# A change to a kernel

A Trainium2 kernel in raw Bass. Each change is traced through the code before it is run; then its result is given, and at the end why.

## The inputs

From the reference program:

~~~python
kernel_name = 'mk_sandwich_d2_jaxref_r4_6c1d9b'
~~~

The reference program's inputs, by name, type and shape:

~~~text
L0_attn_x: float32 [4, 1024, 256]
L0_attn_qkv_w: float32 [768, 256]
L0_attn_qkv_b: float32 [768]
L0_attn_out_w: float32 [256, 256]
L0_attn_out_b: float32 [256]
L0_ffn_W1: float32 [1024, 256]
L0_ffn_b1: float32 [1024]
L0_ffn_W2: float32 [256, 1024]
L0_ffn_b2: float32 [256]
L1_attn_Wq: float32 [1024, 256]
L1_attn_Wk: float32 [1024, 256]
L1_attn_Wv: float32 [1024, 256]
L1_attn_Wo: float32 [256, 1024]
L1_attn_Wg: float32 [1024, 256]
L1_attn_Wog: float32 [1024, 256]
L1_attn_Wd: float32 [16, 256]
L1_attn_bd: float32 [16]
L1_attn_norm_w: float32 [1024]
L1_ffn_gate_W: float32 [256, 8]
L1_ffn_W1: float32 [8, 256, 128]
L1_ffn_b1: float32 [8, 128]
L1_ffn_W2: float32 [8, 128, 256]
L1_ffn_b2: float32 [8, 256]
L1_ffn_Ws1: float32 [256, 128]
L1_ffn_bs1: float32 [128]
L1_ffn_Ws2: float32 [128, 256]
L1_ffn_bs2: float32 [256]
L1_ffn_route_scale: float32 []
~~~

## The kernel

This version passes the check below. Parts that the changes do not touch are left out, as marked.

~~~python
from contextlib import ExitStack
import numpy as np
import concourse.bass as bass
from concourse import mybir
F32 = mybir.dt.float32
F32R = mybir.dt.float32r
BF16 = mybir.dt.bfloat16
ALU = mybir.AluOpType
ACT = mybir.ActivationFunctionType
AX = mybir.AxisListType
P = 128
BATCH, SEQ, D = 4, 1024, 256
TOKENS = BATCH * SEQ
ST = 512
NT = ST // P
NST = TOKENS // ST
KD = D // P
LN_EPS = 1e-5
AH, AD = 16, 16
# ... lines 20 to 22 left out
KT = SEQ // P
QH = SEQ // ST
VW = 32
# ... lines 26 to 33 left out
GH, GD = 16, 64
HID = GH * GD
J = HID // P
RMS_EPS = float(np.finfo(np.float32).eps)
NE, EH = 8, 128
# ... lines 39 to 58 left out
def over_supertiles(eng, body):
    body(0, 0, False)
    body(1, 1, False)
    with eng.Fori(1, NST // 2 - 1) as k:
        body(2 * k, 0, False)
        body(2 * k + 1, 1, False)
    body(NST - 2, 0, False)
    body(NST - 1, 1, True)
def first(i, n):
    return isinstance(i, int) and i < n
def wait_past(eng, sem, value):
    if not isinstance(value, int) or value > 0:
        eng.wait_ge(sem, value)
def tokens(x):
    return x.rearrange("(i n p) c -> i p n c", p=P, n=NT)
def row(x):
    return x.rearrange("(a c) -> a c", a=1).to_broadcast([P, x.shape[0]])
# ... lines 76 to 101 left out
        last = nc.tensor.transpose(ps[:, n * P:(n + 1) * P], src[:, n, k * P:(k + 1) * P], ident[:, :])
# ... lines 103 to 116 left out
    def sb(self, name, shape, dt=F32):
        return self.ctx.enter_context(self.nc.sbuf_tensor(f"{self.name}_sb_{name}", shape, dt))
    def ps(self, name, shape, dt=F32):
        return self.ctx.enter_context(self.nc.psum_tensor(f"{self.name}_ps_{name}", shape, dt))
    def sem(self, name):
        self.taken.append(self.nc.alloc_semaphore(f"{self.name}_{name}"))
        return self.taken[-1]
# ... lines 124 to 130 left out
        ident = m.sb("ident", [P, P])
# ... lines 132 to 138 left out
        part, part_out = stacks.part, stacks.part_out
# ... lines 140 to 143 left out
        ident_in, w_in, b_ready, x_in = m.sem("ident_in"), m.sem("w_in"), m.sem("b_in"), m.sems("x_in", 2)
# ... lines 145 to 152 left out
        PASSES = ((whi, xhi), (whi, xlo), (wlo, xhi))
# ... lines 154 to 166 left out
            def body(i, u, last):
                if isinstance(i, int) and i == NST - 2:
                    stacks.load_first(sp, 0, 0, True)
                if last:
                    stacks.load_second(sp, 0, 0)
                if not (isinstance(i, int) and i >= NST - 2):
                    sp.wait_ge(xn_ready, NT * (i + 1))
                    sp.dma_start(xin[:, u, :, :], xv[i + 2]).then_inc(x_in[u], 16)
                for mt in range(4):
                    sp.wait_ge(lo_ready, 4 * i + mt + 1)
                    sp.dma_start(parts[mt // 2, i, 2 * (mt % 2):2 * (mt % 2) + 2].rearrange("g p c t -> (g p) c t"),
                                 part[:, u, mt, :, :].bitcast(F32)).then_inc(part_out[u], 16)
# ... lines 179 to 213 left out
            def body(i, u, last):
                if not last:
                    stats_of_x(i + 1, 1 - u)
                for mt in range(2):
                    low_part(i, u, mt)
                if not last:
                    normalize_x(i + 1, 1 - u)
                for mt in range(2, 4):
                    low_part(i, u, mt)
                if not last:
                    take_turned(i + 1, 1 - u)
                if first(i, 1):
                    dve.wait_ge(va_set, 2)
                for pair in range(2):
                    take_values(i, u, pair)
# ... lines 229 to 272 left out
            def body(i, u, last):
                for mt in range(4):
                    act.wait_ge(qk_done, 4 * i + mt + 1)
                    if mt == 0 and not first(i, 2):
                        act.wait_ge(part_out[u], 32 * (i - u))
                    nc.scalar.activation(part[:, u, mt, 0, :], psQ[:, mt, :], ACT.Identity,
                                         bias=b_in[:, mt:mt + 1]).then_inc(hi_ready, 1)
                if not last:
                    take_turned(i + 1, 1 - u)
# ... lines 282 to 286 left out
            def body(i, u, last):
                if not last:
                    inverse_root(nc, pool, rs, half, ln_step, LN * (i + 2), rs_ready)
                if first(i, 1):
                    pool.wait_ge(xn_ready, 2 * NT)
                    nc.gpsimd.memset(va[:, :, :, 0:1], 1.0).then_inc(va_set, 1)
                    nc.gpsimd.memset(stacks.v[:, :, AH * VC:], 0.0).then_inc(va_set, 1)
                    pool.wait_ge(va_set, 2)
                    stacks.minus(nc.gpsimd, 0)
                    pool.wait_ge(stacks.minus_set[0], 2)
# ... lines 297 to 305 left out
        self.part = m.sb("part", [P, 2, 4, 2, ST], F32R)
# ... lines 307 to 339 left out
    def sb(self, name, shape, dt=F32):
        t = self.nc.alloc_sbuf_tensor_at(f"{self.name}_sb_{name}", shape, dt, offset=self.at)
        self.at += 4 * int(np.prod(shape[1:]))
        self.at += -self.at % 32
        assert self.at <= self.end, (name, self.at, self.end)
        return t
# ... lines 346 to 350 left out
        part = Area(nc, "ffn", stacks.part_at, stacks.part_at + 32 * kb)
# ... lines 352 to 361 left out
        self.wo, self.b_o, self.b_y = part.sb("wo", [P, KD, D]), part.sb("b_o", [P, D]), part.sb("b_y", [P, D])
# ... lines 363 to 367 left out
        self.ones, self.ident = beside.sb("ones", [P, P]), ident
# ... lines 369 to 388 left out
        self.first_in, self.const_in, self.w_in = m.sem("first_in"), m.sem("const_in"), m.sems("w_in", 2)
        self.x_in, self.a_in = m.sem("x_in"), m.sems("a_in", 2)
        self.sums_ready, self.summed = m.sem("sums_ready"), m.sem("summed")
# ... lines 392 to 402 left out
def phase_attention_ffn(nc, stacks, dens, att_t, x, wo_t, bo, w1_t, b1_cols, w2_t, b2, ident_d, x_out):
    with ExitStack() as ctx:
# ... lines 405 to 407 left out
        ident = m.sb("ident", [P, P])
# ... lines 409 to 417 left out
        psS, psO = psSO[:, 0:3, :], psSO[:, 3, :]
# ... lines 419 to 421 left out
        N_FIRST, N_CONST = 16 * 2, 16 * 2
# ... lines 423 to 664 left out
            def body(b, g, last):
                for qh in range(QH):
                    start = isinstance(b, int) and b == 0 and g == 0 and qh == 0
                    nxt = unit_after(b, g, qh)
                    nxt2 = unit_after(*nxt)
                    if not (last and qh == 1):
                        maxima(*nxt, range(AHEAD, TILES))
                    if not start and not (last and qh == 1):
                        reciprocal(unit(b, g, qh) - 1, 1 - qh)
                    if not last:
                        maxima(*nxt2, range(AHEAD))
# ... lines 676 to 949 left out
            def body(b, g, last):
                for qh in range(QH):
                    u = unit(b, g, qh)
                    start = isinstance(b, int) and b == 0 and g == 0 and qh == 0
                    final = last and qh == 1
                    for s in range(KT):
                        if s == TURN_AT and not final:
                            copy_rows(u + 1, (HG * s + 1) % 3)
                        for i in range(HG):
                            exponentials(u, s, i, not final)
                            if s == LAG - 1 and i == HG - 1 and not start:
                                copy_outputs(u - 1, 1 - qh)
# ... lines 962 to 1026 left out
            def body(b, g, last):
                for qh in range(QH):
                    start = isinstance(b, int) and b == 0 and g == 0 and qh == 0
                    if not (last and qh == 1):
                        split_maxima(*unit_after(b, g, qh))
                    if last and qh == 1:
                        norm_of_projected(0)
                        roots(f_.rs2, f_.stats2, 0, f_.rs2_ready)
                        norm_of_projected(1)
                    if not start:
                        normalize(*unit_before(b, g, qh))
                    if last and qh == 1:
                        roots(f_.rs2, f_.stats2, 1, f_.rs2_ready)
# ... lines 1040 to 1054 left out
def phase_experts(nc, x, gate_w, w1, b1_cols, w2, b2, ws1, bs1_col, ws2, bs2, route_scale, ident_d, gate_rows, x_out):
# ... lines 1056 to 1058 left out
    with ExitStack() as ctx:
# ... lines 1060 to 1069 left out
        ident = m.sb("ident", [P, P])
# ... lines 1071 to 1090 left out
        psX = (psT, psG)
        ident_in, const_in, w_in, x_in = m.sem("ident_in"), m.sem("const_in"), m.sems("w_in", 2), m.sems("x_in", 4)
# ... lines 1093 to 1102 left out
        N_CONST = 16 * 8
# ... lines 1104 to 1241 left out
            def low(n, w, hi, lo):
                dve.wait_ge(w_hi_ready, n + 1)
                shape = "p k e h -> p (k e h)" if n == 0 else "p e h -> p (e h)"
                everything = (slice(None),) * len(w.shape)
                nc.vector.tensor_tensor(lo[everything].rearrange(shape), w[everything].rearrange(shape),
                                        hi[everything].rearrange(shape), ALU.subtract).then_inc(w_lo_ready, 1)
# ... lines 1248 to 1450 left out
        def _(pool):
            def low(c):
                pool.wait_ge(hhi_ready, c + 1)
                if c > 3:
                    pool.wait_ge(y_done, c - 3)
                nc.gpsimd.tensor_tensor(hlo[:, c % 4, :], h[:, c % 4, :], hhi[:, c % 4, :], ALU.subtract).then_inc(hlo_ready, 1)
# ... lines 1457 to 1467 left out
            for i in range(NST):
                for k in range(E):
                    low(E * i + k)
# ... lines 1471 to 1473 left out
                        norm_of_x(i + 2)
# ... lines 1475 to 1497 stand in the diff
        xn = m.sb("xn", [P, NT, D])
        xhi, xlo = m.sb("xhi", [P, 2, KD, ST], F32R), m.sb("xlo", [P, 2, KD, ST], F32R)
        st, mv, rs = m.sb("st", [P, NT, 6]), m.sb("mv", [P, NT, 2]), m.sb("rs", [P, 2, NT])
# ... lines 1501 to 1509 stand in the diff
        kT = m.sb("kT", [P, J, P])
# ... lines 1511 to 1517 stand in the diff
        psX = m.ps("psX", [P, 4, P])
        psW = m.ps("psW", [P, ST])
        psX_flat = psX[:, :, :].rearrange("p j t -> p (j t)")
        psX_kv = psX_flat.rearrange("p (j d) -> p j d", d=GD)
        ident_in, const_in, w_in, x_in = m.sem("ident_in"), m.sem("const_in"), m.sem("w_in"), m.sems("x_in", 2)
        stage_in, w_hi_ready, w_lo_ready, xlo_ready = m.sems("stage_in", 2), m.sem("w_hi_ready"), m.sem("w_lo_ready"), m.sem("xlo_ready")
        const_set, wo_scaled, wd_hi_ready, wd_ready = m.sem("const_set"), m.sem("wo_scaled"), m.sem("wd_hi"), m.sem("wd_ready")
        stats, rs_ready, xn_ready, turned, xT_ready = (m.sem(s) for s in ("stats", "rs_ready", "xn_ready", "turned", "xT_ready"))
# ... lines 1526 to 1532 stand in the diff
        g_done, sig_ready, k_done, kg_ready, v_done, v_ready = (
            m.sem(s) for s in ("g_done", "sig_ready", "k_done", "kg_ready", "v_done", "v_ready"))
        kt_done, kt_ready, kw_ready = m.sem("kt_done"), m.sem("kt_ready"), m.sem("kw_ready")
        qe_ready, a_done, ad_ready = m.sem("qe_ready"), m.sem("a_done"), m.sem("ad_ready")
        s_done, o_done, yT_ready, osq_ready, osum_ready = (
            m.sem(s) for s in ("s_done", "o_done", "yT_ready", "osq_ready", "osum_ready"))
        kv_done, decayed, state_ready, state_zero = (m.sem(s) for s in ("kv_done", "decayed", "state_ready", "state_zero"))
        out_done, square_ready, rs3_ready, y_ready = (m.sem(s) for s in ("out_done", "square_ready", "rs3_ready", "y_ready"))
# ... lines 1541 to 1551 stand in the diff
        def _(sp):
            sp.dma_start(xin[:, 0, :, :], xv[0]).then_inc(x_in[0], 16)
            sp.dma_start(ident[:, :], ident_d).then_inc(ident_in, 16)
# ... lines 1555 to 1571 stand in the diff
                sp.dma_start(decay_rows[u].rearrange("n h t -> h n t"), rows[0:GH, :, :]).then_inc(rows_out, 16)
                sp.wait_ge(e_row_ready, i + 1)
                for odd in range(2):
                    sp.dma_start(decay_exp[u, :, odd].rearrange("n j t -> j n t"),
                                 rows[32 + odd:32 + GH:2, :, :]).then_inc(rows_out, 16)
                sp.wait_ge(rows_out, ROWS_OUT * (i + 1))
# ... lines 1578 to 1591 left out
            def slot(i, u, n, last):
# ... lines 1593 to 1597 left out
                if n == 0 and not first(i, 1):
# ... lines 1599 to 1601 left out
                        sp.dma_start(xin[:, 1 - u, :, :], xv[i + 1]).then_inc(x_in[1 - u], 16)
# ... lines 1603 to 1609 stand in the diff
        @block.tensor
        def _(pe):
# ... lines 1612 to 1647 left out
            def out_project(c):
                pe.wait_ge(yT_ready, 2 * c + 2)
                wait_past(pe, y_ready, c)
                for j in range(J):
                    pe.matmul(psW[:, 0:D], yT[:, j, :], wo[:, j, :], start=(j == 0), stop=(j == J - 1))
                pe.wait_ge(osum_ready, c + 1)
# ... lines 1654 to 1689 stand in the diff
                    j = 4 * g + jj
                    mm = pe.transpose(psX[:, jj, :], kg[:, n % 2, j * P:(j + 1) * P], ident[:, :])
                mm.then_inc(kt_done, 1)
            def half_supertile(i, u, hf, c, turning):
                base = J * i + PAIRS * hf
                def pair(jp, w, done):
                    cols = slice(hf * HALF, (hf + 1) * HALF)
                    for j in (2 * jp, 2 * jp + 1):
                        for k in range(KD):
                            for p, (part, xp) in enumerate(PASSES):
                                mm = pe.matmul(psP[:, jp % 2, (j % 2) * HALF:(j % 2 + 1) * HALF],
# ... lines 1701 to 1719 left out
            def slot(i, u, n, last):
# ... lines 1721 to 1724 left out
                def scores(g):
# ... lines 1726 to 1729 left out
                    for jj in range(4):
                        for odd in range(2):
                            r = slice(GD * odd, GD * (odd + 1))
                            mm = pe.matmul(psA[:, odd, jj, :], kT[r, 4 * g + jj, :], q[r, 4 * g + jj, t],
                                           start=True, stop=True)
                    mm.then_inc(a_done, 1)
                def from_state():
# ... lines 1737 to 1739 left out
# ... lines 1740 to 1756 stand in the diff
                    pe.wait_ge(kw_ready, c + 1)
# ... lines 1758 to 1766 stand in the diff
                        r = slice(GD * (h % 2), GD * (h % 2 + 1))
                        mm = pe.matmul(psX_kv[r, h // 2, :], kg[:, n % 2, h * GD:(h + 1) * GD],
                                       v[:, n % 2, h * GD:(h + 1) * GD], start=True, stop=True)
# ... lines 1770 to 1777 stand in the diff
# ... lines 1778 to 1780 left out
                if n % 2:
# ... lines 1782 to 1788 stand in the diff
                    keys_turned(nxt[0], nxt[2], 0)
                for g in range(2):
                    from_chunk(g)
# ... lines 1792 to 1800 left out
            pe.wait_ge(wd_ready, 1)
# ... lines 1802 to 1805 left out
# ... lines 1806 to 1815 stand in the diff
# ... lines 1816 to 1818 left out
            pe.wait_ge(const_set, 1)
            pe.wait_ge(wo_scaled, 2)
            half_supertile(0, 0, 0, None, False)
# ... lines 1822 to 1828 stand in the diff
            def take_turned(i, u, k):
                act.wait_ge(turned, KD * i + k + 1)
                nc.scalar.copy(xhi[:, u, k, :], psX_flat).then_inc(xT_ready, 1)
# ... lines 1832 to 1845 left out
            def decay_exps(i, u, n, g):
                c = NC * i + n
                act.wait_ge(masked_ready, 2 * c + g + 1)
                act.wait_ge(neg_g_ready, i + 1)
                for h in range(8 * g, 8 * g + 8):
                    done = nc.scalar.activation(dm[:, n % 2, h, :], dm[:, n % 2, h, :], ACT.Exp,
                                                bias=neg_g[:, u, n, h:h + 1])
# ... lines 1853 to 1873 stand in the diff
                wait_past(act, a_done, 2 * c if hf or not first(i, 1) else 0)
                wait_past(act, qe_ready, 2 * c if hf or not first(i, 1) else 0)
# ... lines 1876 to 1888 left out
            def slot(i, u, n, last):
                c = NC * i + n
                ahead = not (last and n == NC - 1)
                ni, nu, nn = after_slot(i, u, n)
                if ahead:
                    sigmoid(ni, nn, 0)
                    if n % 2 == 0:
                        decay_exps(ni, nu, nn, 0)
# ... lines 1897 to 1906 stand in the diff
                    keys_taken(ni, nn, 1)
                for g in range(2):
                    act.wait_ge(yT_ready, 2 * c + g + 1)
                    if g == 0:
                        wait_past(act, osum_ready, c if n or not first(i, 1) else 0)
                    nc.scalar.activation(osq[:, 4 * g:4 * g + 4, :], psO[:, g, :, :], ACT.Square).then_inc(osq_ready, 1)
                    if ahead:
                        take_values(ni, nn, g)
# ... lines 1915 to 1935 stand in the diff
# ... lines 1936 to 1938 left out
# ... lines 1939 to 1945 stand in the diff
# ... lines 1946 to 1979 left out
            def normalize_y(i):
# ... lines 1981 to 2008 stand in the diff
                if g == 0:
                    dve.wait_ge(eg_in[n % 2], 32 * (2 * i + n // 2 + 1))
                    wait_past(dve, s_done, c if n or not first(i, 1) else 0)
                dve.wait_ge(q_ready, J * i + PAIRS * (n // 2) + 2 * g + 2)
                nc.vector.tensor_tensor(qe[:, js, :], q[:, js, (n % 2) * P:(n % 2 + 1) * P], eg[:, n % 2, js, :],
                                        ALU.mult).then_inc(qe_ready, 1)
            def slot(i, u, n, last):
                c = NC * i + n
                ahead = not (last and n == NC - 1)
                ni, nu, nn = after_slot(i, u, n)
                past = n or not first(i, 1)
                def weighted(g):
                    dve.wait_ge(a_done, 2 * c + g + 1)
                    dve.wait_ge(dm_ready, 2 * c + g + 1)
                    for odd in range(2):
                        hs = slice(8 * g + odd, 8 * g + 8, 2)
                        nc.vector.tensor_tensor(dm[:, n % 2, hs, :], psA[:, odd, :, :], dm[:, n % 2, hs, :],
                                                ALU.mult).then_inc(ad_ready, 1)
# ... lines 2027 to 2036 stand in the diff
                    if g == 0:
                        if n % 2 == 0:
                            dve.wait_ge(og_ready, J * i + PAIRS * (n // 2 + 1))
                        wait_past(dve, out_done, c if past else 0)
                    nc.vector.scalar_tensor_tensor(yT[:, js, :], og[:, js, (n % 2) * P:(n % 2 + 1) * P], 1.0, psO[:, g, :, :],
                                                   ALU.add, ALU.mult).then_inc(yT_ready, 1)
                if n % 2 == 0 and past:
                    mean_square(c - 1)
# ... lines 2045 to 2052 stand in the diff
                    take_out(c - 1, (n - 1) % NC, i if n else i - 1)
# ... lines 2054 to 2060 stand in the diff
                    for g in range(2):
                        queries_decayed(ni, nn, g)
# ... lines 2063 to 2087 left out
            def low(n, w):
                dve.wait_ge(w_hi_ready, n + 1)
# ... lines 2090 to 2095 stand in the diff
            for n, w in enumerate((wg, wk)):
# ... lines 2097 to 2119 stand in the diff
            normalize_y(NST - 1)
        @block.gpsimd
        def _(pool):
# ... lines 2123 to 2146 left out
            def slot(i, u, n, last):
                c = NC * i + n
                ahead = not (last and n == NC - 1)
                ni, nu, nn = after_slot(i, u, n)
                if n % 2 == 0:
                    for g in range(2):
# ... lines 2153 to 2159 stand in the diff
                if n == 0 and not first(i, 1):
# ... lines 2161 to 2168 left out
                if ahead:
                    weigh_keys(ni, nu, nn)
                if n == NC - 1 and u == 1 and not last:
                    clear_state(i + 1)
            minus_half(nc, pool, half, half_set)
# ... lines 2174 to 2180 stand in the diff
            pool.wait_ge(wo_scaled, 1)
            nc.gpsimd.tensor_scalar(wo[:, :, :], wo[:, :, :], 0.5, None, ALU.mult).then_inc(wo_scaled, 1)
            for g in range(2):
                mask(0, 0, g)
            weigh_keys(0, 0, 0)
# ... lines 2186 to 2199 stand in the diff
    dens, att_t = scratch("sums", [QH, HG * ST]), scratch("attended", [NST, NG * P, ST])
# ... lines 2201 to 2212 stand in the diff
def kernel(**inputs):
    import concourse.bacc as bacc
    from concourse.bass_utils import run_bass_kernel_spmd
    a = {name: np.asarray(v) for name, v in inputs.items()}
    l0a, l0f, l1a, l1f = "L0_attn_", "L0_ffn_", "L1_attn_", "L1_ffn_"
    def columns(v):
# ... lines 2219 to 2259 left out
~~~

## The check

Each version is built for the chip and then run in the instruction-level simulator with its race detector on. The run must end, and the outputs must be finite and agree with the reference within bounds. A version can fail by a data race, a semaphore race, a deadlock, NaN or inf, wrong values, a read of memory that it has not written, or a refusal by the build. The simulator fills memory that was never written with NaN and refuses most reads of bytes that still belong to an earlier tile.

## Change 1, to the kernel above

~~~diff
--- before.py
+++ after.py
@@ -1475,23 +1475,21 @@
             norm_of_y(NST - 1)
 HALF = ST // 2
 NC = NT
+HEADS = 96 + GH
 MASKED = -1.0e30
 def gla_constants():
     s, t = np.arange(P)[:, None], np.arange(P)[None, :]
     return {
-        "up_to": (s <= t).astype(np.float32),
-        "after": (s > t).astype(np.float32),
         "masked": np.where(s > t, np.float32(MASKED), np.float32(0)).astype(np.float32),
     }
-def phase_gla(nc, x, wq_t, wk_t, wv_t, wg_t, wog_t, wo_t, wd_t, bd, norm_cols, ident_d, const, decay_rows, decay_exp,
+def phase_gla(nc, x, wq_t, wk_t, wv_t, wg_t, wog_t, wo_t, wd_t, bd, norm_cols, ident_d, masked_d, decay_rows, decay_exp,
               x_out):
     with ExitStack() as ctx:
         m = Place(nc, ctx, "gla")
         wg, wk, wv, wq, wog = (m.sb(s, [P, 2, KD, HID], F32R) for s in ("wg", "wk", "wv", "wq", "wog"))
-        wo, wd, wd_parts = m.sb("wo", [P, J, D]), m.sb("wd", [P, KD, GH]), m.sb("wd_parts", [P, 2, KD, GH], F32R)
-        b_d, norm_w = m.sb("b_d", [P, GH]), m.sb("norm_w", [P, J])
-        ident, up_to, after = m.sb("ident", [P, P]), m.sb("up_to", [P, P]), m.sb("after", [P, P])
-        masked = m.sb("masked", [P, P])
+        wo, wd, wd_parts = m.sb("wo", [P, J, D]), m.sb("wd", [P, KD, GH]), m.sb("wd_parts", [P, 2, KD, P], F32R)
+        b_d, norm_w = m.sb("b_d", [HEADS, 1]), m.sb("norm_w", [P, J])
+        ident, masked = m.sb("ident", [P, P]), m.sb("masked", [P, P])
         ones = m.sb("ones", [P, 1])
         half, half_set = m.sb("half", [P, NT]), m.sem("half_set")
         xin = m.sb("xin", [P, 2, NT, D])
@@ -1501,9 +1499,9 @@
         st2, mv2, rs2 = m.sb("st2", [P, NT, 6]), m.sb("mv2", [P, NT, 2]), m.sb("rs2", [P, 2, NT])
         rs3 = m.sb("rs3", [P, 2, 1])
         y = m.sb("y", [P, NT, D])
-        z, zabs, sp_t = (m.sb(s, [P, NC, GH]) for s in ("z", "zabs", "softplus"))
+        z, chunk_sum = m.sb("z", [HEADS, NC, P]), m.sb("chunk_sum", [HEADS, NC, 1])
         neg_g, to_end = m.sb("neg_g", [P, 2, NC, GH]), m.sb("to_end", [P, 2, NC, GH])
-        rows = m.sb("rows", [32 + GH, NC, P])
+        rows = m.sb("rows", [HEADS, NC, P])
         q, og = m.sb("q", [P, J, HALF]), m.sb("og", [P, J, HALF])
         sg = m.sb("sg", [P, 2, ST])
         kg, v = m.sb("kg", [P, 2, HID]), m.sb("v", [P, 2, HID])
@@ -1511,7 +1509,7 @@
         eg, qe, osq = m.sb("eg", [P, 2, J, P]), m.sb("qe", [P, J, P]), m.sb("osq", [P, J, P])
         dm = m.sb("dm", [P, 2, GH, P])
         yT, osum = m.sb("yT", [P, J, P]), m.sb("osum", [P, P])
-        state = m.sb("state", [P, J, P])
+        state = m.sb("state", [P, J, GD])
         psP = m.ps("psP", [P, 2, ST])
         psA = m.ps("psA", [P, 2, 4, P])
         psO = m.ps("psO", [P, 2, 4, P])
@@ -1526,7 +1524,8 @@
         stats2, rs2_ready, yn_ready = m.sem("stats2"), m.sem("rs2_ready"), m.sem("yn_ready")
         z_done, z_ready, soft, sp_ready = m.sem("z_done"), m.sem("z_ready"), m.sem("soft"), m.sem("sp_ready")
         cols_done, neg_g_ready, to_end_ready = m.sem("cols_done"), m.sem("neg_g_ready"), m.sem("to_end_ready")
-        rows_done, g_row_ready, e_row_ready, rows_out = (m.sem(s) for s in ("rows_done", "g_row_ready", "e_row_ready", "rows_out"))
+        summed, g_row_ready, e_row_ready, rows_out = (m.sem(s) for s in ("summed", "g_row_ready", "e_row_ready", "rows_out"))
+        left_ready, bias_set, wd_clear = m.sem("left_ready"), m.sem("bias_set"), m.sem("wd_clear")
         dm_in, eg_in = m.sems("dm_in", 2), m.sems("eg_in", 2)
         masked_ready, dm_ready = m.sem("masked_ready"), m.sem("dm_ready")
         q_done, q_ready, og_done, og_ready = (m.sem(s) for s in ("q_done", "q_ready", "og_done", "og_ready"))
@@ -1541,11 +1540,21 @@
         xo_ready, x_outd = m.sem("xo_ready"), m.sem("x_out")
         xv, ov = tokens(x), tokens(x_out)
         stages = (q, og)
-        N_CONST = 16 * 5
+        N_CONST = 16 * (4 + 1 + 4)
+        N_W = 16 * (1 + 4)
+        N_STAGE = (16, 16, 32, 32, 32 + 16 * 4 * KD)
         PAIRS = J // 2
+        COLS = HEADS - 64
         PASSES = ((0, xhi), (0, xlo), (1, xhi))
         ROWS_OUT = 16 * 3
+        wd_again = wd[:, :, :].rearrange("p k (a h) -> p k a h", a=1).to_broadcast([P, KD, P // 32, GH])
+        def wd_heads(part):
+            return wd_parts[:, part, :, :].rearrange("p k (r h) -> p k r h", h=32)[:, :, :, 0:GH]
+        columns = psX_flat[:, 0:NC * COLS].rearrange("p (n c) -> p n c", c=COLS)
         block = ctx.enter_context(nc.Block())
+        def each_supertile(eng, body):
+            for i in range(NST):
+                body(i, i % 2, i == NST - 1)
         def after_slot(i, u, n):
             return (i, u, n + 1) if n < NC - 1 else (i + 1, 1 - u, 0)
         @block.sync
@@ -1555,17 +1564,30 @@
             for n, d in enumerate((wg_t, wk_t, wv_t, wq_t, wog_t)):
                 if n >= 2:
                     sp.wait_ge(w_lo_ready, n - 1)
-                sp.dma_start(stages[n % 2][:, :, :].rearrange("p j t -> p (j t)").rearrange("p (k o) -> p k o", k=KD),
-                             d.rearrange("(k p) o -> p k o", p=P)).then_inc(stage_in[n % 2], 16)
+                stage = stages[n % 2][:, :, :].rearrange("p j t -> p (j t)").rearrange("p (k o) -> p k o", k=KD)
+                if n < 4:
+                    sp.dma_start(stage, d.rearrange("(k p) o -> p k o", p=P)).then_inc(stage_in[n % 2], 16)
+                else:
+                    for k in range(KD):
+                        for half_p in range(2):
+                            for odd in range(2):
+                                sp.dma_start(stage[:, k].rearrange("p (m c) -> p m c", c=GD)[:, J * odd + half_p:J * (odd + 1):2],
+                                             d[k * P:(k + 1) * P].rearrange("p (h j b c) -> p h j b c", h=2, b=2, c=GD)
+                                             [:, half_p, :, odd]).then_inc(stage_in[n % 2], 16)
                 if n != 1:
                     continue
-                for w, dd in ((wd, wd_t), (wo, wo_t)):
-                    sp.dma_start(w[:, :, :], dd.rearrange("(k p) o -> p k o", p=P)).then_inc(w_in, 16)
-                sp.dma_start(b_d[:, :], row(bd)).then_inc(const_in, 16)
-                sp.dma_start(up_to[:, :], const["up_to"]).then_inc(const_in, 16)
-                sp.dma_start(after[:, :], const["after"]).then_inc(const_in, 16)
-                sp.dma_start(masked[:, :], const["masked"]).then_inc(const_in, 16)
-                sp.dma_start(norm_w[:, :], norm_cols).then_inc(const_in, 16)
+                sp.dma_start(wd[:, :, :], wd_t.rearrange("(k p) o -> p k o", p=P)).then_inc(w_in, 16)
+                sp.wait_ge(bias_set, 1)
+                for r in range(0, HEADS, 32):
+                    sp.dma_start(b_d[r:r + GH, :], bd.rearrange("(h a) -> h a", a=1)).then_inc(const_in, 16)
+                sp.dma_start(masked[:, :], masked_d).then_inc(const_in, 16)
+                for half_p in range(2):
+                    for odd in range(2):
+                        to = slice(GD * half_p, GD * (half_p + 1)), slice(4 * odd, 4 * (odd + 1))
+                        sp.dma_start(wo[to[0], to[1], :], wo_t.rearrange("(h j b c) o -> h b c j o", h=2, b=2, c=GD)
+                                     [half_p, odd]).then_inc(w_in, 16)
+                        sp.dma_start(norm_w[to[0], to[1]],
+                                     norm_cols[GD * odd:GD * (odd + 1), 4 * half_p:4 * (half_p + 1)]).then_inc(const_in, 16)
             sp.dma_start(xin[:, 1, :, :], xv[1]).then_inc(x_in[1], 16)
             def rows_to_dram(i, u):
                 sp.wait_ge(g_row_ready, i + 1)
@@ -1603,7 +1625,7 @@
             def body(i, u, last):
                 for n in range(NC):
                     slot(i, u, n, last)
-            over_supertiles(sp, body)
+            each_supertile(sp, body)
             sp.wait_ge(xo_ready, NST)
             sp.dma_start(ov[NST - 1], y[:, :, :]).then_inc(x_outd, 16)
             sp.wait_ge(x_outd, 16 * NST)
@@ -1654,36 +1676,28 @@
                 pe.matmul(psW[:, D:D + 1], osum[:, :], ones[:, :], start=True, stop=True).then_inc(out_done, 1)
             def decay_inputs(i, u):
                 pe.wait_ge(xlo_ready, KD * (i + 1))
-                for n in range(NC):
-                    for k in range(KD):
-                        for p, (part, xp) in enumerate(PASSES):
-                            mm = pe.matmul(psX[:, 0, n * GH:(n + 1) * GH], xp[:, u, k, n * P:(n + 1) * P],
-                                           wd_parts[:, part, k, :], start=(k == 0 and p == 0),
-                                           stop=(k == KD - 1 and p == 2))
+                for k in range(KD):
+                    for p, (part, xp) in enumerate(PASSES):
+                        mm = pe.matmul(psX_flat, wd_parts[:, part, k, :], xp[:, u, k, :], start=(k == 0 and p == 0),
+                                       stop=(k == KD - 1 and p == 2))
                 mm.then_inc(z_done, 1)
             def decay_columns(i):
-                pe.wait_ge(sp_ready, i + 1)
-                wait_past(pe, kt_ready, 0 if first(i, 1) else 2 * (NC * (i - 1) + 3) + 2)
-                all_sp = sp_t[:, :, :].rearrange("p n h -> p (n h)")
-                pe.matmul(psX[:, 0, 0:NC * GH], up_to[:, :], all_sp, start=True, stop=True)
-                pe.matmul(psX[:, 0, NC * GH:2 * NC * GH], after[:, :], all_sp, start=True, stop=True).then_inc(cols_done, 1)
-            def decay_rows_of(i):
+                pe.wait_ge(left_ready, i + 1)
                 if not first(i, 1):
                     pe.wait_ge(state_ready, NC * i)
                 else:
-                    pe.wait_ge(neg_g_ready, 1)
-                    pe.wait_ge(to_end_ready, 1)
+                    pe.wait_ge(z_ready, 1)
                 for n in range(NC):
-                    mm = pe.matmul(psX[0:GH, n, :], sp_t[:, n, :], up_to[:, :], start=True, stop=True)
-                mm.then_inc(rows_done, 1)
+                    mm = pe.transpose(columns[:, n, :], rows[64:HEADS, n, :], ident[64:HEADS, 64:HEADS])
+                mm.then_inc(cols_done, 1)
             def keys_turned(i, n, g):
                 c = NC * i + n
                 pe.wait_ge(kg_ready, 2 * c + g + 1)
                 if g:
                     pe.wait_ge(kt_ready, 2 * c + 1)
                 elif n == 0:
-                    pe.wait_ge(g_row_ready, i + 1)
-                    pe.wait_ge(e_row_ready, i + 1)
+                    pe.wait_ge(neg_g_ready, i + 1)
+                    pe.wait_ge(to_end_ready, i + 1)
                 else:
                     pe.wait_ge(state_ready, c)
                 for jj in range(4):
@@ -1740,17 +1754,21 @@
                     else:
                         pe.wait_ge(state_ready, c)
                     wait_past(pe, osq_ready, 2 * c if n or not first(i, 1) else 0)
-                    for j in range(J):
-                        mm = pe.matmul(psO[:, j // 4, j % 4, :], state[:, j, :], qe[:, j, :], start=(j % 4 == 0),
-                                       stop=False, skip_group_check=True)
+                    for jj in range(4):
+                        for half_p in range(2):
+                            for odd in range(2):
+                                r, j = slice(GD * odd, GD * (odd + 1)), 4 * half_p + jj
+                                mm = pe.matmul(psO[GD * half_p:GD * (half_p + 1), odd, jj, :], state[r, j, :], qe[r, j, :],
+                                               start=(jj == 0), stop=False, skip_group_check=True)
                     mm.then_inc(s_done, 1)
-                def from_chunk(g):
-                    pe.wait_ge(ad_ready, 2 * (2 * c + g) + 2)
-                    pe.wait_ge(v_ready, 2 * c + g + 1)
+                def from_chunk(odd):
+                    if odd == 0:
+                        pe.wait_ge(ad_ready, 2 * (2 * c + 1) + 2)
+                        pe.wait_ge(v_ready, 2 * c + 2)
                     for jj in range(4):
-                        for odd in range(2):
-                            h = 2 * (4 * g + jj) + odd
-                            mm = pe.matmul(psO[GD * odd:GD * (odd + 1), g, jj, :], v[:, n % 2, h * GD:(h + 1) * GD],
+                        for half_p in range(2):
+                            h = 2 * (4 * half_p + jj) + odd
+                            mm = pe.matmul(psO[GD * half_p:GD * (half_p + 1), odd, jj, :], v[:, n % 2, h * GD:(h + 1) * GD],
                                            dm[:, n % 2, h, :], start=False, stop=True, skip_group_check=True)
                     mm.then_inc(o_done, 1)
                 def update():
@@ -1758,9 +1776,6 @@
                     pe.wait_ge(v_ready, 2 * c + 2)
                     if n == 2 and not last:
                         pe.wait_ge(z_ready, 2 * (i + 1) + 1)
-                    elif n == 3 and not last:
-                        pe.wait_ge(neg_g_ready, i + 2)
-                        pe.wait_ge(to_end_ready, i + 2)
                     else:
                         pe.wait_ge(kt_ready, 2 * c + 2)
                     for h in range(GH):
@@ -1770,8 +1785,6 @@
                     mm.then_inc(kv_done, 1)
                 scores(0)
                 from_state()
-                if n == 3 and not last:
-                    decay_columns(i + 1)
                 if n == 2 and not last:
                     decay_inputs(i + 1, 1 - u)
                 if ahead:
@@ -1782,7 +1795,7 @@
                     out_project(c - 1)
                 scores(1)
                 if n == 3 and not last:
-                    decay_rows_of(i + 1)
+                    decay_columns(i + 1)
                 if ahead:
                     gate(*nxt, 1)
                     key(*nxt, 1)
@@ -1806,10 +1819,7 @@
             key(0, 0, 0, 0)
             gate(0, 0, 0, 1)
             key(0, 0, 0, 1)
-            pe.wait_ge(const_in, N_CONST)
-            pe.wait_ge(z_ready, 1)
             decay_columns(0)
-            decay_rows_of(0)
             pe.wait_ge(w_lo_ready, 3)
             values(0, 0, 0, 0)
             keys_turned(0, 0, 0)
@@ -1822,7 +1832,7 @@
             def body(i, u, last):
                 for n in range(NC):
                     slot(i, u, n, last)
-            over_supertiles(pe, body)
+            each_supertile(pe, body)
             out_project(NC * NST - 1)
         @block.scalar
         def _(act):
@@ -1853,21 +1863,18 @@
                 done.then_inc(dm_ready, 1)
             def softplus(i):
                 act.wait_ge(z_ready, 2 * i + 2)
-                nc.scalar.activation(zabs[:, :, :], zabs[:, :, :], ACT.Exp, scale=-1.0).then_inc(soft, 1)
+                nc.scalar.activation(rows[:, :, :], rows[:, :, :], ACT.Exp, scale=-1.0).then_inc(soft, 1)
                 act.wait_ge(soft, 2 * i + 1)
-                nc.scalar.activation(zabs[:, :, :], zabs[:, :, :], ACT.Ln, bias=1.0).then_inc(soft, 1)
+                nc.scalar.activation(rows[:, :, :], rows[:, :, :], ACT.Ln, bias=1.0).then_inc(soft, 1)
             def take_columns(i, u):
                 act.wait_ge(cols_done, i + 1)
                 act.wait_ge(neg_g_ready, i + 1)
                 if not first(i, 2):
                     act.wait_ge(kw_ready, NC * (i - 1))
-                nc.scalar.activation(to_end[:, u, :, :].rearrange("p n h -> p (n h)"), psX[:, 0, NC * GH:2 * NC * GH],
-                                     ACT.Exp, scale=-1.0).then_inc(to_end_ready, 1)
+                nc.scalar.activation(to_end[:, u, :, :], columns[:, :, 32:COLS], ACT.Exp).then_inc(to_end_ready, 1)
             def take_rows(i):
-                act.wait_ge(rows_done, i + 1)
                 act.wait_ge(g_row_ready, i + 1)
-                wait_past(act, rows_out, 0 if first(i, 1) else ROWS_OUT * i)
-                nc.scalar.activation(rows[32:32 + GH, :, :], psX[0:GH, :, :], ACT.Exp, scale=-1.0).then_inc(e_row_ready, 1)
+                nc.scalar.activation(rows[32:32 + GH, :, :], rows[32:32 + GH, :, :], ACT.Exp).then_inc(e_row_ready, 1)
             def half_supertile(i, u, hf, turning):
                 base = J * i + PAIRS * hf
                 c = NC * i + 2 * hf
@@ -1897,10 +1904,10 @@
                     if n == 2 and not last:
                         softplus(i + 1)
                     if n == 3:
-                        take_columns(ni, nu)
+                        take_rows(ni)
                     sigmoid(ni, nn, 1)
                     if n == 3:
-                        take_rows(ni)
+                        take_columns(ni, nu)
                     keys_taken(ni, nn, 0)
                     if n % 2 == 0:
                         decay_exps(ni, nu, nn, 1)
@@ -1915,21 +1922,22 @@
                 if n % 2 and ahead:
                     half_supertile(ni, nu, nn // 2, n == 1 and not last)
             def high(n, w):
-                act.wait_ge(stage_in[n % 2], 16 * (n // 2 + 1))
+                act.wait_ge(stage_in[n % 2], N_STAGE[n])
                 nc.scalar.copy(w[:, 0, :, :].rearrange("p k o -> p (k o)"),
                                stages[n % 2][:, :, :].rearrange("p j t -> p (j t)")).then_inc(w_hi_ready, 1)
             for n, w in enumerate((wg, wk)):
                 high(n, w)
                 take_turned(0, 0, n)
-            act.wait_ge(w_in, 32)
-            nc.scalar.copy(wd_parts[:, 0, :, :], wd[:, :, :]).then_inc(wd_hi_ready, 1)
+            act.wait_ge(w_in, N_W)
+            act.wait_ge(wd_clear, 1)
+            nc.scalar.copy(wd_heads(0), wd_again).then_inc(wd_hi_ready, 1)
             for h in range(2):
                 sigmoid(0, 0, h)
             softplus(0)
             high(2, wv)
-            take_columns(0, 0)
             take_rows(0)
             high(3, wq)
+            take_columns(0, 0)
             for g in range(2):
                 take_values(0, 0, g)
                 keys_taken(0, 0, g)
@@ -1939,7 +1947,7 @@
             def body(i, u, last):
                 for n in range(NC):
                     slot(i, u, n, last)
-            over_supertiles(act, body)
+            each_supertile(act, body)
         @block.vector
         def _(dve):
             s, s2 = Steps(LN), Steps(LN)
@@ -1981,28 +1989,32 @@
                 normalize_with(nc, dve, y, y, mv2, rs2, rs2_ready, i + 1, yn_ready)
             def decay_logits(i):
                 dve.wait_ge(z_done, i + 1)
-                nc.vector.tensor_tensor(z[:, :, :], psX[:, 0, 0:NC * GH].rearrange("p (n h) -> p n h", h=GH),
-                                        b_d[:, :].rearrange("p (n h) -> p n h", n=1).to_broadcast([P, NC, GH]),
-                                        ALU.add).then_inc(z_ready, 1)
+                nc.vector.tensor_scalar(z[:, :, :], psX[0:HEADS, :, :], b_d[:, 0:1], None, ALU.add).then_inc(z_ready, 1)
                 dve.wait_ge(z_ready, 2 * i + 1)
-                nc.vector.scalar_tensor_tensor(zabs[:, :, :], z[:, :, :], -1.0, z[:, :, :], ALU.mult,
+                if not first(i, 1):
+                    dve.wait_ge(rows_out, ROWS_OUT * i)
+                    dve.wait_ge(cols_done, i)
+                nc.vector.scalar_tensor_tensor(rows[:, :, :], z[:, :, :], -1.0, z[:, :, :], ALU.mult,
                                                ALU.max).then_inc(z_ready, 1)
             def decays(i):
                 dve.wait_ge(soft, 2 * i + 2)
-                if not first(i, 1):
-                    dve.wait_ge(rows_done, i)
-                nc.vector.scalar_tensor_tensor(sp_t[:, :, :], z[:, :, :], 0.0, zabs[:, :, :], ALU.max,
-                                               ALU.add).then_inc(sp_ready, 1)
+                dve.wait_ge(const_set, 1)
+                nc.vector.scalar_tensor_tensor(z[:, :, :], z[:, :, :], 0.0, rows[:, :, :], ALU.max, ALU.add).then_inc(sp_ready, 1)
+                dve.wait_ge(sp_ready, i + 1)
+                for n in range(NC):
+                    done = nc.vector.tensor_tensor_scan(rows[:, n, :], ones[0:HEADS, :].to_broadcast([HEADS, P]), z[:, n, :],
+                                                        0.0, ALU.mult, ALU.subtract)
+                done.then_inc(g_row_ready, 1)
+                dve.wait_ge(g_row_ready, i + 1)
+                nc.vector.tensor_copy(chunk_sum[96:HEADS, :, :], rows[96:HEADS, :, P - 1:P]).then_inc(summed, 1)
+                dve.wait_ge(summed, i + 1)
+                nc.vector.tensor_tensor(rows[96:HEADS, :, :], chunk_sum[96:HEADS, :, :].to_broadcast([GH, NC, P]),
+                                        rows[96:HEADS, :, :], ALU.subtract).then_inc(left_ready, 1)
             def take_columns(i, u):
                 dve.wait_ge(cols_done, i + 1)
                 if not first(i, 2):
                     dve.wait_ge(dm_ready, 2 * NC * (i - 1))
-                nc.vector.tensor_copy(neg_g[:, u, :, :].rearrange("p n h -> p (n h)"),
-                                      psX[:, 0, 0:NC * GH]).then_inc(neg_g_ready, 1)
-            def take_rows(i):
-                dve.wait_ge(rows_done, i + 1)
-                wait_past(dve, rows_out, 0 if first(i, 1) else ROWS_OUT * i)
-                nc.vector.tensor_scalar(rows[0:GH, :, :], psX[0:GH, :, :], -1.0, None, ALU.mult).then_inc(g_row_ready, 1)
+                nc.vector.tensor_scalar(neg_g[:, u, :, :], columns[:, :, 0:GH], -1.0, None, ALU.mult).then_inc(neg_g_ready, 1)
             def queries_decayed(i, n, g):
                 c = NC * i + n
                 js = slice(4 * g, 4 * g + 4)
@@ -2027,10 +2039,7 @@
                 def update():
                     dve.wait_ge(kv_done, c + 1)
                     dve.wait_ge(decayed, c + 1)
-                    for odd in range(2):
-                        r = slice(GD * odd, GD * (odd + 1))
-                        last_add = nc.vector.tensor_tensor(state[r, :, r], psX_kv[r, :, :], state[r, :, r], ALU.add)
-                    last_add.then_inc(state_ready, 1)
+                    nc.vector.tensor_tensor(state[:, :, :], psX_kv[:, :, :], state[:, :, :], ALU.add).then_inc(state_ready, 1)
                 def take_outputs(g):
                     js = slice(4 * g, 4 * g + 4)
                     dve.wait_ge(o_done, 2 * c + g + 1)
@@ -2045,8 +2054,6 @@
                 weighted(0)
                 if n == 2 and not last:
                     decay_logits(i + 1)
-                if n == 3 and not last:
-                    take_columns(i + 1, 1 - u)
                 if ahead:
                     gated_keys(ni, nn, 0)
                 if n % 2 == 0 and past:
@@ -2054,7 +2061,7 @@
                 update()
                 weighted(1)
                 if n == 3 and not last:
-                    take_rows(i + 1)
+                    take_columns(i + 1, 1 - u)
                 if n % 2:
                     mean_square(c - 1)
                 if n % 2 == 0:
@@ -2090,6 +2097,8 @@
                 nc.vector.tensor_tensor(w[:, 1, :, :].rearrange("p k o -> p (k o)"),
                                         stages[n % 2][:, :, :].rearrange("p j t -> p (j t)"),
                                         w[:, 0, :, :].rearrange("p k o -> p (k o)"), ALU.subtract).then_inc(w_lo_ready, 1)
+            nc.vector.memset(b_d[:, :], 0.0).then_inc(bias_set, 1)
+            nc.vector.memset(wd_parts[:, :, :, :].bitcast(F32), 0.0).then_inc(wd_clear, 1)
             nc.vector.memset(ones[:, :], 1.0).then_inc(const_set, 1)
             stats_of_x(0, 0)
             normalize_x(0, 0)
@@ -2097,23 +2106,22 @@
                 low(n, w)
                 take_turned(0, 0, n)
             dve.wait_ge(wd_hi_ready, 1)
-            nc.vector.tensor_tensor(wd_parts[:, 1, :, :], wd[:, :, :], wd_parts[:, 0, :, :], ALU.subtract).then_inc(wd_ready, 1)
+            nc.vector.tensor_tensor(wd_heads(1), wd_again, wd_heads(0), ALU.subtract).then_inc(wd_ready, 1)
             dve.wait_ge(const_in, N_CONST)
             for h in range(2):
                 gated_keys(0, 0, h)
             decay_logits(0)
             low(2, wv)
             decays(0)
+            low(3, wq)
             take_columns(0, 0)
-            take_rows(0)
-            low(3, wq)
             low(4, wog)
             for g in range(2):
                 queries_decayed(0, 0, g)
             def body(i, u, last):
                 for n in range(NC):
                     slot(i, u, n, last)
-            over_supertiles(dve, body)
+            each_supertile(dve, body)
             mean_square(NC * NST - 1)
             take_out(NC * NST - 1, NC - 1, NST - 1)
             stats_of_y(NST - 1)
@@ -2153,7 +2161,7 @@
                         mask(ni, nn, g)
                 pool.wait_ge(s_done, c + 1)
                 pool.wait_ge(eg_in[n % 2], 32 * (2 * i + n // 2 + 1))
-                nc.gpsimd.tensor_tensor(state[:, :, :], state[:, :, :], eg[:, n % 2, :, P - 1:P].to_broadcast([P, J, P]),
+                nc.gpsimd.tensor_tensor(state[:, :, :], state[:, :, :], eg[:, n % 2, :, P - 1:P].to_broadcast([P, J, GD]),
                                         ALU.mult).then_inc(decayed, 1)
                 if n or not first(i, 1):
                     root_square(c - 1)
@@ -2174,7 +2182,7 @@
             inverse_root(nc, pool, rs, half, stats, LN, rs_ready)
             clear_state(0)
             pool.wait_ge(const_in, N_CONST)
-            pool.wait_ge(w_in, 32)
+            pool.wait_ge(w_in, N_W)
             nc.gpsimd.tensor_tensor(wo[:, :, :], wo[:, :, :],
                                     norm_w[:, :].rearrange("p (j c) -> p j c", c=1).to_broadcast([P, J, D]),
                                     ALU.mult).then_inc(wo_scaled, 1)
@@ -2186,14 +2194,14 @@
             def body(i, u, last):
                 for n in range(NC):
                     slot(i, u, n, last)
-            over_supertiles(pool, body)
+            each_supertile(pool, body)
             root_square(NC * NST - 1)
             inverse_root(nc, pool, rs2, half, stats2, LN * NST, rs2_ready)
             residual(NST - 1, 1)
 def sandwich(nc, x, qkv_w_t, qkv_b, qkv_b_cols, out_w_t, out_b, ffn_w1_t, ffn_b1_cols, ffn_w2_t, ffn_b2,
              wq_t, wk_t, wv_t, wo_t, wg_t, wog_t, wd_t, bd, norm_cols,
              gate_w, moe_w1, moe_b1_cols, moe_w2, moe_b2, ws1, bs1_col, ws2, bs2, route_scale,
-             ident, up_to, after, masked, out):
+             ident, masked, out):
     def scratch(name, shape, dt=F32):
         return nc.dram_tensor(name, shape, dt, kind="Internal").ap()
     parts = scratch("qk_parts", [2, NST, NG, HG * AD, 2, ST])
@@ -2201,12 +2209,11 @@
     x2, x3 = (scratch(f"stream{k}", [TOKENS, D]) for k in (2, 3))
     decay_rows, decay_exp = scratch("decay_rows", [2, NC, GH, P]), scratch("decay_exp", [2, NC, 2, J, P])
     gate_rows = scratch("gate_rows", [2, NE, ST])
-    const = {"up_to": up_to, "after": after, "masked": masked}
     with ExitStack() as ctx:
         stacks = Stacks(Place(nc, ctx, "stack"), parts)
         phase_qkv(nc, x, qkv_w_t, qkv_b, qkv_b_cols, ident, parts, stacks)
         phase_attention_ffn(nc, stacks, dens, att_t, x, out_w_t, out_b, ffn_w1_t, ffn_b1_cols, ffn_w2_t, ffn_b2, ident, x2)
-    phase_gla(nc, x2, wq_t, wk_t, wv_t, wg_t, wog_t, wo_t, wd_t, bd, norm_cols, ident, const,
+    phase_gla(nc, x2, wq_t, wk_t, wv_t, wg_t, wog_t, wo_t, wd_t, bd, norm_cols, ident, masked,
               decay_rows, decay_exp, x3)
     phase_experts(nc, x3, gate_w, moe_w1, moe_b1_cols, moe_w2, moe_b2, ws1, bs1_col, ws2, bs2, route_scale,
                   ident, gate_rows, out)
~~~

### Trace

1. Hunks in order.
 - `HEADS = 112`; `up_to` and `after` go.
 - `wd_parts` widens to 128 columns, `b_d` becomes `[112, 1]`; `z`, `rows` hold heads on partitions; `chunk_sum` is new, `state` is `[P, J, GD]`.
 - Semaphores `summed`, `left_ready`, `bias_set`, `wd_clear` are added; `rows_done` goes. `N_CONST`, `N_W`, `N_STAGE` change.
 - Loops become `each_supertile`, fully unrolled.
 - SP loads permute `wog`, `wo`, `norm_w`, and replicate `b_d`.
 - PE: logits into `psX_flat`, decay columns by transposes, state and chunk products into permuted `psO`.
 - ACT, DVE: softplus in `rows`, a scan, reordered `take_rows`/`take_columns`, one-piece state update. Pool: narrower broadcast, `N_W`.

2. DMA counts. `const_in`: bias rows 0, 32, 64, 96 give 4, the mask 1, `norm_w` 4; 9·16 = 144 = `N_CONST`. `w_in`: `wd` plus four `wo` pieces, 80 = `N_W`. `stage_in[0]`: 16 after wg, 32 after wv, then KD·2·2 = 8 transfers, 160; `N_STAGE[4]` = 32+16·4·2 = 160. `stage_in[1]`: 16, 32. Each wait is for the full total, so partial completions cannot satisfy it.

3. Do the permutations agree? PE puts head `h = 2 * (4 * half_p + jj) + odd` at `psO[GD * half_p:..., odd, jj]`, so yT block 4·odd+jj, half half_p. For h = 11: half_p 1, jj 1, odd 1, block 5, upper half. `wo[64:128, 4:8]` takes `(h j b c)` with h=1, b=1; j=1 is row group 4+2+1 = 7? With h=2, b=2, the j extent is 4, and the head index is 8·1+2·1+1 = 11, correct. `norm_w` reads `norm_cols[64:128, 4:8]`, column 5, odd half: head 11. wog group m = 8·odd+half_p+2·jj = 11, column 704 = block 5, upper half. All three agree; q, k and state keep natural order.

4. State product. `state[r, j, :]` is K=64, M=64, and `qe[r, j, :]` has the same partitions. Does a `start` wipe a sibling? `start=(jj == 0)` occurs once per bank (odd) and per pair of quadrants (half_p), before jj 1..3 there, and the Trainium skill's PSUM page says clearing is per bank and quadrants. The later writes overwrite, then `from_chunk` adds. Row tile 0 goes to bank 0 and row tile 64 to bank 1, so concurrent row tiles do not share a bank.

5. `from_chunk(0)` waits `ad_ready` 4c+4 and `v_ready` 2c+2. `weighted` gives two increments per g, four per chunk: for c=0, 4; for c=31, 128. DVE issues `weighted(1)` before any `take_outputs`, and it depends on `scores(1)`, which PE issues before the chunk products. No cycle is visible. Reuse of `psO` is guarded by `osq_ready, 2 * c`, each osq following its yT.

6. `state` update: `psX_kv` is 8·64 = 512 columns, both halves written by the 16 matmuls. One DVE add on 128 partitions matches Pool's `[P, J, GD]` broadcast; `decayed` and `kv_done` waits remain.

7. Logits. `wd_parts` gaps: memset on DVE increments `wd_clear`, ACT waits it and `N_W` before `wd_heads(0)`, DVE writes `wd_heads(1)` after `wd_hi_ready`. All 128 columns are written. `b_d` is memset, then SP waits `bias_set`, then DMA, and DVE waits `N_CONST`. Gap partitions give z=0, exp 1, ln 2: finite. The bitcast memset leaves zeros, which are unchanged by F32R rounding. The wd broadcast has three free dims (2, 4, 16).

8. `rows` life. For supertile i, DVE waits `rows_out` 48·i and `cols_done` i before writing |z|. i=1: 48 and 1; i=7: 336 and 7. The DMA readers (partitions 0–15, 32–47) and PE readers (64–111) are thus done; ACT's in-place exp precedes the DMA through `e_row_ready`. SP has stored supertile i−1 before its chunks can run, so the wait ends. `take_rows` lost its own `rows_out` wait: question, can it overwrite a pending DMA? It waits `g_row_ready`, whose DVE chain already holds that wait, so that closes.

9. Scan: state·1 − z yields −cumsum; the old rows were −1 times the up_to sums. z finishes under `sp_ready`, and `g_row_ready` hangs on the last of four in-order scans. `ones` is guarded by `const_set`. `chunk_sum` is −total; copy, `summed` wait, then −total + cum = minus the sum after t. Exp of that equals the old `to_end`; `neg_g` is −1·(−cum), the old sign. The read of last column into `chunk_sum` precedes the in-place subtract by the wait. Its reuse is ordered by `left_ready` → `cols_done`.

10. Columns: transposing `rows[64:112, n, :]` with `ident[64:112, 64:112]` gives `[128, 48]`; four take 192 of 512 columns of psX. Columns 0:16 are partitions 64–79, 32:48 are 96–111. K=48 starts at row 64, a legal start. Rows 80–95 were written too.

11. psX ownership. At n=2 logits follow `xlo_ready`; `update` waits `z_ready` 2(i+1)+1, the read of psX. At n=3 `update` now falls to `kt_ready` 2c+2, proper since nothing else used psX between. Then `decay_columns` waits `state_ready` 4(i+1) and `left_ready`; next `keys_turned` with n=0 waits `neg_g_ready` and `to_end_ready`, covering both readers. ACT waits `neg_g_ready` before reading, so ACT and DVE do not collide in the bank.

12. Order at n=3. PE: update, scores(1), columns, gate(1). DVE: update, weighted(1), take_columns. ACT: take_rows, sigmoid(1), take_columns, keys_taken. Each waits on earlier items only. Prologue: DVE memsets free SP; ACT softplus, high(2), take_rows, high(3), take_columns; DVE low(2), decays, low(3), take_columns. high(3) needs `w_lo_ready` 2, already given, and ACT's take_columns waits DVE's `neg_g` write, reached after low(3). PE's dropped `const_in` wait served `up_to` only.

13. Unrolling: u = i%2 and last at i=7 match the old calls; `first` still holds for plain integers. Space: z group +1280, `wd_parts` +1792, constants −1024, state −2048: about level. The host call lies in lines left out.

14. No fault survives. The riskiest new access is the in-place reuse of `rows` by three engines and DMA, closed by `dve.wait_ge(rows_out, ROWS_OUT * i)` with `dve.wait_ge(cols_done, i)`. What remains is builder acceptance of the zeroed F32R weights and the scan operands. The forecast is a pass.

Verdict before the run: it passes the check (chance of passing: 79 in 100).

### Result

The version passed the check. It also gave the right result on a Trainium2 chip.

## Why change 1 passed

A near version was refused by the build:

~~~text
AssertionError: Cannot rearrange SBTensorHandle or PSumTensorHandle across different partitions
  line 2261, in kernel: sandwich(nc, **args, out=out)
  line 2213, in sandwich: phase_gla(nc, x2, wq_t, wk_t, wv_t, wg_t, wog_t, wo_t, wd_t, bd, norm_cols, ident, masked,
  line 1557, in phase_gla: @block.sync
  line 1571, in _: sp.dma_start(stage[:, k].rearrange("p (b j h c) -> h b p j c", b=2, h=2, c=GD)[half_p, odd],
~~~

From that version to this one (the hunks that bear on the fault; 7 others are left out):

~~~diff
--- before.py
+++ after.py
@@ -1569,7 +1572,7 @@
                         for half_p in range(2):
                             for odd in range(2):
-                                sp.dma_start(stage[:, k].rearrange("p (b j h c) -> h b p j c", b=2, h=2, c=GD)[half_p, odd],
-                                             d[k * P:(k + 1) * P].rearrange("p (h j b c) -> h b p j c", b=2, h=2, c=GD)
-                                             [half_p, odd]).then_inc(stage_in[n % 2], 16)
+                                sp.dma_start(stage[:, k].rearrange("p (m c) -> p m c", c=GD)[:, J * odd + half_p:J * (odd + 1):2],
+                                             d[k * P:(k + 1) * P].rearrange("p (h j b c) -> p h j b c", h=2, b=2, c=GD)
+                                             [:, half_p, :, odd]).then_inc(stage_in[n % 2], 16)
                 if n != 1:
                     continue
~~~

In the near version the SBUF destination was written as `stage[:, k].rearrange("p (b j h c) -> h b p j c", b=2, h=2, c=GD)[half_p, odd]`. That moves `p` out of dim 0, and the builder refused it: "Cannot rearrange SBTensorHandle or PSumTensorHandle across different partitions". The deciding rule comes from the message; the Trainium skill's SBUF page gives the related reason, that an operand takes its partitions from dim 0 alone.

The passing version keeps `p` first with `"p (m c) -> p m c"` and selects `J * odd + half_p:J * (odd + 1):2`. These are the same blocks, m = 8·odd + 2·j + half_p. The assertion does not bind the DRAM source, which may be regrouped across its first axis; `wo_t` still is. The assertion stopped the build at this line, so the near version's later code was not run. The switch to `each_supertile` is not tied to the message.

In the computation the most exposed place is `rows`, written in place by DVE and ACT and read by PE and DMA. Before the next |z| write, `dve.wait_ge(rows_out, ROWS_OUT * i)` waits for all three DMAs of each earlier supertile (48·i) and `dve.wait_ge(cols_done, i)` for PE's transposes. `rows_out` also covers ACT's exponential, because the DMAs of those rows wait on `e_row_ready`.

The trace in hindsight. Step 8 decided the riskiest reuse, and steps 3 and 11 closed layout and `psX` ownership. Step 12 is false in "served `up_to` only": the removed `decay_columns` multiplied by `after` as well. Step 13 is false in "z group +1280": 2048 + 16 − 768 is +1296, since `chunk_sum` was dropped from the sum; with `b_d` at −60 the total is about −44 bytes, so level stands. Step 2 counted `wog`'s transfers but did not examine the partition order of their SBUF side, where the near version failed. The call orders in steps 5 and 12 (`take_outputs`, PE's `update`) partly rest on left-out lines. The pass settles step 14's doubts about F32R zeros and scan operands.

To carry over. When a weight load is permuted on its way into SBUF, check that the SBUF side's rearrange keeps the partition axis in dim 0 and that the block slices name the same blocks as the DRAM side. When a buffer is reused in place, match its next write to the waits covering every reader.
